# A change to a kernel

A Trainium2 kernel in raw Bass. Each change is traced through the code before it is run; then its result is given, and at the end why.

## The inputs

The reference program's inputs, by name, type and shape:

~~~text
x: float32 [8, 112, 256]
ctx_1024: float32 [8, 375, 256]
mask_Bx1xSxS2_ik1: int32 [8, 1, 112, 375]
L0_attn_Wa_w: float32 [256, 256]
L0_attn_Wa_b: float32 [256]
L0_attn_Wb_w: float32 [256, 256]
L0_attn_Wb_b: float32 [256]
L0_attn_Wo_w: float32 [256, 256]
L0_attn_Wo_b: float32 [256]
L0_attn_C_w: float32 [256, 256]
L0_attn_C_b: float32 [256]
L0_attn_ln_g: float32 [256]
L0_attn_ln_b: float32 [256]
L0_attn_f1_w: float32 [1024, 256]
L0_attn_f1_b: float32 [1024]
L0_attn_f2_w: float32 [256, 1024]
L0_attn_f2_b: float32 [256]
L0_attn_p_w: float32 [256, 256]
L0_attn_p_b: float32 [256]
L0_attn_head_weights: float32 [16]
L0_xattn_Wq: float32 [256, 256]
L0_xattn_bq: float32 [256]
L0_xattn_Wk: float32 [256, 256]
L0_xattn_bk: float32 [256]
L0_xattn_Wv: float32 [256, 256]
L0_xattn_bv: float32 [256]
L0_ffn_w_router: float32 [256, 8]
L0_ffn_w_gating: float32 [256, 8]
L0_ffn_w_gate: float32 [8, 256, 1024]
L0_ffn_w_up: float32 [8, 256, 1024]
L0_ffn_w_down: float32 [8, 1024, 256]
~~~

## The kernel

This version passes the check below. Parts that the changes do not touch are left out, as marked.

~~~python
import concourse.bass as bass
from concourse import mybir
from contextlib import ExitStack
F32 = mybir.dt.float32
F32R = mybir.dt.float32r
I32 = mybir.dt.int32
ALU = mybir.AluOpType
ACT = mybir.ActivationFunctionType
AX = mybir.AxisListType
B, S, D = 8, 112, 256
SK = 375
H, DH = 16, 16
P = 128
KB = D // P
T = B * S
HALF = T // 2
BH = B // 2
FF = 1024
NF = FF // P
E = 8
KT, NK = 125, 3
HH = H // KB
HG = 4
VW = DH + 1
RING = 4
LEAD = RING - 1
LN_EPS = 1e-5
MASKED = -1e30
W_A, W_B, W_O, W_C, W_P, W_Q, W_K, W_V = range(8)
C_A, C_B, C_Q, C_K, C_F1, C_F2 = 0, 2, 4, 6, 8, 16
R_C, R_O, R_HEAD, R_G, R_B, R_P, R_V = range(7)
GATE_SCALE = 10.0 / (1.0 + 1.4901161193847656e-08)
TB = (0, 0, 2, 4, 4, 6, 0, 2)
ZB = (6, 0)
def decoder_layer(nc, x, context, mask, square, ff1, ff2, columns, rows, router, gate, up, down, constants, out):
    ctx = ExitStack()
    with ctx:
        def sb(name, shape, dt=F32, to=ctx):
            return to.enter_context(nc.sbuf_tensor(name, shape, dt))
        def sem(name):
            return ctx.enter_context(nc.semaphore(name))
        xs = sb("xs", [S, B, D])
        xpb = sb("xpb", [S, B, D])
        consts = sb("consts", [P, P + HH])
        cols = sb("cols", [P, 18])
        rowv = sb("rowv", [KT, 7, D])
        wsq = sb("wsq", [P, 8, KB, D])
# ... lines 48 to 56 left out
        qhi = sb("qhi", [P, KB, T], F32R)
        qlo = sb("qlo", [P, KB, T], F32R)
        ident = consts[:, 0:P]
        headmask = consts[:, P:P + HH]
        cw_dram = nc.dram_tensor("cw_dram", (E, T), F32, kind="Internal").ap()
        bank = ctx.enter_context(nc.psum_tensor("bank", [P, 8, 512], F32))
        one = ctx.enter_context(ExitStack())
# ... lines 64 to 79 left out
        one.close()
        two = ctx.enter_context(ExitStack())
        cxt = sb("cxt", [P, 2, KB, SK], to=two)
        khi = sb("khi", [P, 2, KB, SK + 1], F32R, to=two)
        klo = sb("klo", [P, 2, KB, SK + 1], F32R, to=two)
        vs = sb("vs", [KT, 2, NK, H, VW], to=two)
        mask_in = sb("mask_in", [S, 2, SK], I32, to=two)
        mbias = sb("mbias", [S, 2, SK + 1], F32R, to=two)
        some = sb("some", [S, 2, 1], to=two)
        qbh = sb("qbh", [P, 2, KB, HH, S], F32R, to=two)
        qbl = sb("qbl", [P, 2, KB, HH, S], F32R, to=two)
        smax = sb("smax", [S, 2, H], to=two)
        scored = sb("scored", [S, 2, SK], to=two)
        diag = sb("diag", [S, KB, HH, S], F32R, to=two)
        irep = sb("irep", [S, HG, S], F32R, to=two)
        minus = sb("minus", [S, KT + 1], F32R, to=two)
        prob = sb("prob", [KT, KB, NK, HH * S], to=two)
        osum = sb("osum", [S, H], to=two)
        orec = sb("orec", [S, H], to=two)
# ... lines 99 to 135 left out
        p_done, x1_ready, q_done, q_float, q_ready = (
            sem("p_done"), sem("x1_ready"), sem("q_done"), sem("q_float"), sem("q_ready"))
        kv_done, khi_ready, kv_out, mb_ready, mb_some = (
            sem("kv_done"), sem("khi_ready"), sem("kv_out"), sem("mb_ready"), sem("mb_some"))
        qb_ready, s_done, max_ready, diag_ready = (
            sem("qb_ready"), sem("s_done"), sem("max_ready"), sem("diag_ready"))
        st_done, exp_done, pv_done, o_out, o_step = (
            sem("st_done"), sem("exp_done"), sem("pv_done"), sem("o_out"), sem("o_step"))
        att_consts = sem("att_consts")
# ... lines 145 to 147 left out
        w_hi, w_lo, g_done, u_done, silu_ready, h_float, hhi_ready, h_split = map(
            sem, ("w_hi", "w_lo", "g_done", "u_done", "silu_ready", "h_float", "hhi_ready", "h_split"))
        chunk_used, y_out, acc_done, fin_done, fin_out = map(
            sem, ("chunk_used", "y_out", "acc_done", "fin_done", "fin_out"))
        START = ((st_done, 1), (kv_out, 1), (max_ready, 2), (exp_done, 2), (pv_done, 2), (o_out, 1),
                 (diag_ready, 3), (chunk_used, RING), (silu_ready, 1), (h_float, 2), (h_split, 1),
                 (y_out, 1), (acc_done, 1))
        def started(s):
            return sum(n for other, n in START if other is s)
        def at(eng, s, count):
            eng.wait_ge(s, count + started(s))
        def at_all(eng, *counts):
            for s, n in counts:
                at(eng, s, n)
                eng.sem_inc(passed, 1)
        def begin(eng, *sems):
            for s in sems:
                eng.sem_inc(s, started(s))
        def half(b):
            return slice(b * HALF, (b + 1) * HALF)
        def seq(b):
            return slice(b * S, (b + 1) * S)
        def pair(n):
            return bank[:, n:n + 2, 0:HALF]
# ... lines 172 to 174 left out
        def raw_part(slot, what):
            if what < 2:
                return raw[:, slot, what * 4 * D:(what + 1) * 4 * D].rearrange("p (k f) -> p k f", k=KB)
            return raw[:, slot, 8 * D:12 * D].rearrange("p (n d) -> p n d", n=4)
        def raw_chunk(slot, n, what):
            if what < 2:
                return raw_part(slot, what)[:, :, n * P:(n + 1) * P]
            return raw_part(slot, 2)[:, n, :]
        def chunk(w, r, what):
            part = w[:, r, what * 2 * P:(what + 1) * 2 * P]
            return part.rearrange("p (k f) -> p k f", k=KB) if what < 2 else part
        block = ctx.enter_context(nc.Block())
        @block.sync
        def _(sp):
            xv = x.rearrange("s (n b) d -> n s b d", n=2)
            sp.dma_start(xs[:, 0:BH, :], xv[0]).then_inc(in_x[0], 16)
            sp.dma_start(consts[:, :], constants).then_inc(in_consts, 16)
            sp.dma_start(cols[:, :], columns).then_inc(in_consts, 16)
            sp.dma_start(xs[:, BH:B, :], xv[1]).then_inc(in_x[1], 16)
            sp.dma_start(wsq[:, W_A:W_B + 1, :, :], square[:, W_A:W_B + 1, :, :]).then_inc(in_ab, 16)
            sp.dma_start(wsq[:, W_O:W_C + 1, :, :], square[:, W_O:W_C + 1, :, :]).then_inc(in_oc, 16)
            sp.dma_start(rowv[:, :, :], rows.rearrange("r d -> (r d)").partition_broadcast(KT)
                         .rearrange("s (r d) -> s r d", r=7)).then_inc(in_rows, 16)
            sp.dma_start(raw[:, 0, 0:KB * FF], ff1.rearrange("p k f -> p (k f)")).then_inc(in_ff[0], 16)
            sp.dma_start(raw[:, 1, 0:NF * D], ff2.rearrange("p n d -> p (n d)")).then_inc(in_ff[1], 16)
            sp.dma_start(wsq[:, W_P:W_Q + 1, :, :], square[:, W_P:W_Q + 1, :, :]).then_inc(in_pq, 16)
            sp.dma_start(wsq[:, W_K:W_V + 1, :, :], square[:, W_K:W_V + 1, :, :]).then_inc(in_kv, 16)
            sp.dma_start(wrt[:, :, :], router).then_inc(in_router, 16)
            def load_experts(e, s):
                f = slice(s * FF // 2, (s + 1) * FF // 2)
                n = slice(s * NF // 2, (s + 1) * NF // 2)
                sp.dma_start(raw_part(s, 0), gate_v[e, :, :, f]).then_inc(in_w[s], 16)
                sp.dma_start(raw_part(s, 1), up_v[e, :, :, f]).then_inc(in_w[s], 16)
                sp.dma_start(raw_part(s, 2), down_v[e, :, n, :]).then_inc(in_w[s], 16)
            def load_batch(b, s):
                sp.dma_start(cxt[:, s, :, :], context[b]).then_inc(in_ctx[s], 16)
                sp.dma_start(mask_in[:, s, :], mask[b]).then_inc(in_mask[s], 16)
            sp.wait_ge(ffw_hi, 4)
            sp.wait_ge(ffw_lo, 4)
            load_experts(0, 0)
            load_experts(0, 1)
            sp.wait_ge(q_ready, 2)
            load_batch(0, 0)
            load_batch(1, 1)
            with sp.Fori(0, 3) as i:
                for s in range(2):
                    at_all(sp, (kv_done, 5 * (2 * i + s) + 5), (mb_ready, 2 * i + s + 1))
                    load_batch(2 * i + 2 + s, s)
            with sp.Fori(1, E) as e:
                for s in range(2):
                    at_all(sp, (w_hi, 8 * (e - 1) + 4 * s + 4), (w_lo, 8 * (e - 1) + 4 * s + 4))
                    load_experts(e, s)
            ov = out.rearrange("b s d -> s b d")
            for n in range(4):
                sp.wait_ge(fin_out, n + 1)
                sp.dma_start(ov[:, 2 * n:2 * n + 2, :], xs[:, 2 * n:2 * n + 2, :]).then_inc(out_done, 16)
            sp.wait_ge(out_done, 64)
        @block.gpsimd
        def _(pool):
            count = [0]
            def link(ins):
                count[0] += 1
                ins.then_inc(pool_step, 1)
                pool.wait_ge(pool_step, count[0])
            begin(pool, diag_ready, acc_done)
            link(pool.memset(nhalf[:, :], -0.5))
            def rsqrt(ln, h):
                pool.wait_ge(var_ready, 2 * ln + h + 1)
                bs = slice(h * BH, (h + 1) * BH)
                pool.tensor_tensor(rstd[:, ln, bs], var[:, ln, bs], nhalf[:, bs], ALU.pow).then_inc(rstd_ready, 1)
            rsqrt(0, 0)
            rsqrt(0, 1)
            for n, (hi, lo) in enumerate(((w1hi, w1lo), (w2hi, w2lo))):
                for c in range(2):
                    pool.wait_ge(ffw_hi, 2 * n + c + 1)
                    src = raw[:, n, c * FF:(c + 1) * FF]
                    pool.tensor_tensor(lo[:, c, :], src, hi[:, c, :].bitcast(F32), ALU.subtract).then_inc(ffw_lo, 1)
            for ln in (1, 2):
                rsqrt(ln, 0)
                rsqrt(ln, 1)
            def spread(b, s):
                for k in range(KB):
                    for dst, src in ((qbh, qhi), (qbl, qlo)):
                        q = src[:, k, bass.ds(b * S, S)].bitcast(F32).unsqueeze(1).to_broadcast([P, HH, S])
                        m = headmask.unsqueeze(2).to_broadcast([P, HH, S])
                        pool.tensor_tensor(dst[:, s, k, :, :], q, m, ALU.mult).then_inc(qb_ready, 1)
            def diagonals(b, s, first=False):
                for k in range(KB):
                    at(pool, max_ready, H * b + HH * (k + 1))
                    if not first:
                        at(pool, st_done, 6 * (b - 1) + 3 * (k + 1))
                    i = ident[0:S, 0:S].unsqueeze(1).to_broadcast([S, HH, S])
                    m = smax[:, s, k * HH:(k + 1) * HH].unsqueeze(2).to_broadcast([S, HH, S])
                    pool.tensor_tensor(diag[:, k, :, :], i, m, ALU.mult).then_inc(diag_ready, 1)
            pool.wait_ge(q_ready, 2)
            spread(0, 0)
            diagonals(0, 0, True)
            def attend(b, s):
                at(pool, st_done, 6 * b)
                spread(b + 1, 1 - s)
                diagonals(b + 1, 1 - s)
            with pool.Fori(0, 3) as i:
                for s in range(2):
                    attend(2 * i + s, s)
            attend(6, 0)
            def split_low(e, n):
                at(pool, w_hi, 8 * e + n + 1)
                for what in range(3):
                    ins = pool.tensor_tensor(chunk(wlo, n % RING, what), raw_chunk(n // 4, n % 4, what),
                                             chunk(whi, n % RING, what).bitcast(F32), ALU.subtract)
                ins.then_inc(w_lo, 1)
            def accumulate(e):
                for m in range(KB):
                    at(pool, y_out, KB * e + m + 1)
                    at(pool, acc_done, KB * e + m)
                    pool.tensor_tensor(acc[:, m, :], acc[:, m, :], yw[:, m, :], ALU.add).then_inc(acc_done, 1)
            for n in range(LEAD):
                split_low(0, n)
# ... lines 293 to 298 left out
            for n in range(LEAD):
                split_low(1, n)
            def expert(e, more):
                accumulate(e - 1)
                for n in range(LEAD, NF):
                    split_low(e, n)
                if more:
                    for n in range(LEAD):
                        split_low(e + 1, n)
# ... lines 308 to 310 left out
            accumulate(E - 1)
        @block.scalar
        def _(act):
            begin(act, exp_done, silu_ready)
            def turn_out(n, dst):
                act.wait_ge(turned, n + 1)
                act.activation(dst, pair(TB[n]), ACT.Copy).then_inc(turned_out, 1)
            turn_out(0, nT[:, :, half(0)])
            turn_out(1, nT[:, :, half(1)])
            act.wait_ge(in_consts, 32)
            for h in range(2):
                for m in range(KB):
                    act.wait_ge(ab_done, 4 * h + m + 1)
                    act.activation(aT[:, m, half(h)], bank[:, 2 + m, 0:HALF], ACT.Tanh,
                                   bias=cols[:, C_A + m:C_A + m + 1]).then_inc(a_ready, 1)
            for n, hi in enumerate((w1hi, w2hi)):
                act.wait_ge(in_ff[n], 16)
                for c in range(2):
                    act.activation(hi[:, c, :], raw[:, n, c * FF:(c + 1) * FF], ACT.Copy).then_inc(ffw_hi, 1)
            act.wait_ge(h_ready, 4)
            turn_out(2, uT[:, :, half(0)])
            turn_out(3, uT[:, :, half(1)])
            for n in range(NF):
# ... lines 334 to 336 left out
                act.activation(fT[:, n % 2, :].rearrange("p (h t) -> p h t", h=2), pair(2 * (n % 2)), ACT.Gelu,
                               bias=cols[:, C_F1 + n:C_F1 + n + 1]).then_inc(gelu_ready, 1)
            turn_out(4, nT[:, :, half(0)])
            turn_out(5, nT[:, :, half(1)])
            def key_high(b, s, k):
                act.wait_ge(kv_done, 5 * b + k + 1)
                act.activation(khi[:, s, k, 0:SK], bank[:, 7, 0:SK], ACT.Identity,
                               bias=cols[:, C_K + k:C_K + k + 1]).then_inc(khi_ready, 1)
            def exps(b, u):
                k, t = u // NK, u % NK
                at(act, st_done, 6 * b + u + 1)
                at(act, pv_done, 2 * b + k - 1)
                act.activation(prob[:, k, t, :].rearrange("p (g t) -> p g t", g=2),
                               bank[0:KT, 2 + 2 * (u % 2):4 + 2 * (u % 2), 0:HG * S], ACT.Exp).then_inc(exp_done, 1)
            act.wait_ge(q_ready, 2)
            key_high(0, 0, 0)
            key_high(0, 0, 1)
            def attend(b, s, more):
                for u in range(6):
                    exps(b, u)
                    if more and u < 2:
                        key_high(b + 1, 1 - s, u)
            with act.Fori(0, 3) as i:
                for s in range(2):
                    attend(2 * i + s, s, True)
            attend(6, 0, True)
# ... lines 363 to 376 left out
            for j, scale in enumerate((1.0, GATE_SCALE)):
                act.activation(lg[:, :, j, :], lg[:, :, j, :], ACT.Exp, scale=scale).then_inc(soft_exp, 1)
            act.wait_ge(cwT_done, 1)
            act.activation(cwT[:, :].rearrange("e (h t) -> e h t", h=2), bank[0:E, 5:7, 0:HALF], ACT.Copy)\
# ... lines 381 to 386 left out
            def silu(e, n):
                f = 8 * e + n
                act.wait_ge(g_done, f + 1)
                at(act, h_float, f - 1)
                act.activation(sg[:, n % 2, :].rearrange("p (h t) -> p h t", h=2), pair(0), ACT.Silu)\
                   .then_inc(silu_ready, 1)
            def expert(e, more):
                for n in range(NF):
                    silu(e, n)
                    if n < NF - LEAD:
                        split_high(e, n + LEAD)
                    elif more:
                        split_high(e + 1, n + LEAD - NF)
# ... lines 400 to 403 left out
        def _(dve):
            count = [0]
            def did(ins):
                count[0] += 1
                ins.then_inc(dve_step, 1)
            def sync():
                dve.wait_ge(dve_step, count[0])
# ... lines 411 to 421 left out
            def normalize(ln, h, src, dst):
                dve.wait_ge(rstd_ready, 2 * ln + h + 1)
                for b in range(h * BH, (h + 1) * BH):
                    did(dve.tensor_scalar(dst[:, b, :], src[:, b, :], mv[:, ln, b, 0:1], rstd[:, ln, b:b + 1],
                                          ALU.subtract, ALU.mult))
                sync()
# ... lines 428 to 452 left out
                def over(r):
                    return rowv[0:S, r, :].unsqueeze(1).to_broadcast([S, BH, D])
# ... lines 455 to 475 left out
            for n in range(NF):
# ... lines 477 to 481 left out
                dve.tensor_tensor(flo[:, n % 2, :], fT[:, n % 2, :], fhi[:, n % 2, :].bitcast(F32),
                                  ALU.subtract).then_inc(f_split, 1)
            dve.wait_ge(f2_done, NF)
            for m in range(KB):
                dve.scalar_tensor_tensor(hT[:, m, :].rearrange("p (h t) -> p h t", h=2), pair(4 + 2 * m),
                                         cols[:, C_F2 + m:C_F2 + m + 1],
                                         uT[:, m, :].rearrange("p (h t) -> p h t", h=2),
                                         ALU.add, ALU.add).then_inc(v_ready, 1)
            for h in range(2):
                for n in range(2):
# ... lines 492 to 499 left out
            for h in range(2):
                for m in range(KB):
                    dve.wait_ge(q_done, 2 * h + m + 1)
                    dve.tensor_scalar(qf[:, m, half(h)], bank[:, 2 * h + m, 0:HALF], cols[:, C_Q + m:C_Q + m + 1],
                                      float(DH) ** -0.5, ALU.add, ALU.mult).then_inc(q_float, 1)
                dve.wait_ge(q_float, 2 * h + 2)
                did(dve.tensor_copy(qhi[:, :, half(h)], qf[:, :, half(h)]))
                sync()
                dve.tensor_tensor(qlo[:, :, half(h)], qf[:, :, half(h)], qhi[:, :, half(h)].bitcast(F32),
                                  ALU.subtract).then_inc(q_ready, 1)
            dve.wait_ge(q_ready, 2)
            dve.tensor_copy(irep[:, :, :], ident[0:S, 0:S].unsqueeze(1).to_broadcast([S, HG, S])).then_inc(att_consts, 1)
            dve.memset(orec[:, :], -1.0).then_inc(att_consts, 1)
            dve.wait_ge(att_consts, 2)
            dve.tensor_copy(minus[:, :], orec[:, 0:1].to_broadcast([S, KT + 1])).then_inc(att_consts, 1)
            dve.memset(vs[:, :, :, :, DH:VW], 1.0).then_inc(att_consts, 1)
            dve.memset(khi[:, :, :, SK:SK + 1].bitcast(F32), 0.0).then_inc(att_consts, 1)
            def key_low(b, s, k):
                dve.wait_ge(khi_ready, KB * b + k + 1)
                dve.scalar_tensor_tensor(klo[:, s, k, 0:SK], bank[:, 7, 0:SK], cols[:, C_K + k:C_K + k + 1],
                                         khi[:, s, k, 0:SK].bitcast(F32), ALU.add, ALU.subtract).then_inc(kv_out, 1)
            def values(b, s, t):
                dve.wait_ge(kv_done, 5 * b + KB + t + 1)
                dve.tensor_tensor(vs[:, s, t, :, 0:DH], bank[0:KT, 7, 0:D].rearrange("t (h d) -> t h d", h=H),
                                  rowv[:, R_V, :].rearrange("t (h d) -> t h d", h=H), ALU.add).then_inc(kv_out, 1)
            def mask_bias(b, s, loads, first=False):
                dve.wait_ge(in_mask[s], loads)
                if not first:
                    at(dve, st_done, 6 * (b - 1))
                dve.tensor_scalar(mbias[:, s, 0:SK], mask_in[:, s, :], 0.0, MASKED, ALU.is_equal, ALU.mult)\
                   .then_inc(mb_ready, 1)
                dve.wait_ge(mb_ready, b + 1)
                dve.tensor_reduce(some[:, s, :], mbias[:, s, 0:SK].bitcast(F32), AX.X, ALU.max).then_inc(mb_some, 1)
                dve.wait_ge(mb_some, 2 * b + 1)
                dve.tensor_scalar(some[:, s, :], some[:, s, :], -1.0, None, ALU.is_ge).then_inc(mb_some, 1)
            def row_max(b, s, h):
                at_all(dve, (s_done, H * b + h + 1), (max_ready, H * b + h - 1),
                       *([(diag_ready, 2 * b - 2)] if h == 0 else []))
                dve.tensor_tensor_reduce(out=scored[:, h % 2, :], in0=bank[0:S, h % 2, 0:SK],
                                         in1=mbias[:, s, 0:SK].bitcast(F32), scale=1.0, scalar=3 * MASKED,
                                         op0=ALU.add, op1=ALU.max, accum_out=smax[:, s, h:h + 1])\
                   .then_inc(max_ready, 1)
            def output(b, s):
                at(dve, pv_done, 2 * b + 2)
                o = bank[0:S, 6, 0:H * VW].rearrange("s (h v) -> s h v", h=H)
                dve.reciprocal(orec[:, :], o[:, :, DH]).then_inc(o_step, 1)
                dve.wait_ge(o_step, 3 * b + 1)
                dve.tensor_scalar(osum[:, :], orec[:, :], some[:, s, :], None, ALU.mult).then_inc(o_step, 1)
                dve.wait_ge(o_step, 3 * b + 2)
                dve.tensor_tensor(att[:, :, :], o[:, :, 0:DH], osum[:, :].unsqueeze(2).to_broadcast([S, H, DH]),
                                  ALU.mult).then_inc(o_step, 1)
                dve.wait_ge(o_step, 3 * b + 3)
                xb = xs[:, bass.ds(b, 1), :].rearrange("s o d -> s (o d)")
                dve.tensor_tensor(xb, xb, att[:, :, :].rearrange("s h d -> s (h d)"), ALU.add).then_inc(o_out, 1)
            key_low(0, 0, 0)
            key_low(0, 0, 1)
            for t in range(NK):
                values(0, 0, t)
            mask_bias(0, 0, 16, True)
            for h in range(H):
                row_max(0, 0, h)
            def attend(b, s, before, more, loads):
                if more:
                    key_low(b + 1, 1 - s, 0)
                    key_low(b + 1, 1 - s, 1)
                if before:
                    output(b - 1, 1 - s)
                if more:
                    mask_bias(b + 1, 1 - s, loads)
                    values(b + 1, 1 - s, 0)
                    for h in range(H):
                        if h == 5:
                            values(b + 1, 1 - s, 1)
                        if h == 10:
                            values(b + 1, 1 - s, 2)
                        row_max(b + 1, 1 - s, h)
            attend(0, 0, False, True, 16)
            with dve.Fori(0, 3) as i:
                for s in (1, 0):
# ... lines 579 to 587 left out
            for h in range(2):
# ... lines 589 to 591 left out
                dve.tensor_tensor(x3lo[:, :, half(h)], x3T[:, :, half(h)], x3hi[:, :, half(h)].bitcast(F32),
                                  ALU.subtract).then_inc(x3_split, 1)
            dve.wait_ge(lg_done, 1)
            logits = bank[0:S, 4, 0:B * 2 * E].rearrange("s (b j e) -> s b j e", b=B, j=2)
            did(dve.tensor_reduce(lmax[:, :, :], logits, AX.X, ALU.max))
            sync()
            dve.tensor_tensor(lg[:, :, :, :].rearrange("s b j e -> s (b j) e"), logits.rearrange("s b j e -> s (b j) e"),
                              lmax[:, :, :].rearrange("s b j -> s (b j)").unsqueeze(2).to_broadcast([S, 2 * B, E]),
                              ALU.subtract).then_inc(lg_ready, 1)
            dve.wait_ge(soft_exp, 2)
            did(dve.tensor_reduce(lsum[:, :, :], lg[:, :, :, :], AX.X, ALU.add))
# ... lines 603 to 620 left out
            def hidden(e, n):
# ... lines 622 to 631 left out
                dve.tensor_tensor(hlo[:, n % 2, :], hid[:, :], hhi[:, n % 2, :].bitcast(F32),
                                  ALU.subtract).then_inc(h_split, 1)
            def weigh(e, first=False):
                at(dve, chunk_used, 8 * e + 8)
                for m in range(KB):
                    if not first:
                        at(dve, acc_done, KB * (e - 1) + m + 1)
                    dve.tensor_tensor(yw[:, m, :].rearrange("p (h t) -> p h t", h=2), pair(4 + 2 * m),
                                      cwb[:, bass.ds(e, 1), :].rearrange("p o (h t) -> p (o h) t", h=2),
                                      ALU.mult).then_inc(y_out, 1)
            for n in range(NF):
                hidden(0, n)
# ... lines 644 to 649 left out
            for n in range(4):
                dve.wait_ge(fin_done, n + 1)
                dve.tensor_tensor(xs[:, 2 * n:2 * n + 2, :], bank[0:S, n, :].rearrange("s (b d) -> s b d", b=2),
                                  xs[:, 2 * n:2 * n + 2, :], ALU.add).then_inc(fin_out, 1)
        @block.tensor
        def _(pe):
            begin(pe, st_done, pv_done, chunk_used)
            mm = pe.matmul
            def turn(n, src, h):
                for k in range(KB):
                    for b in range(BH):
                        ins = pe.transpose(bank[:, TB[n] + k, b * S:(b + 1) * S],
                                           src[:, h * BH + b, k * P:(k + 1) * P], ident[0:S, 0:S])
                ins.then_inc(turned, 1)
# ... lines 664 to 741 left out
                        ins = mm(bank[:, 2 * h + m, 0:HALF], wsq[:, W_Q, k, m * P:(m + 1) * P], nT[:, k, half(h)],
                                 start=k == 0, stop=k == KB - 1)
                    ins.then_inc(q_done, 1)
            def key_value(b, s, g, loads=None):
                if loads is not None:
                    pe.wait_ge(in_ctx[s], loads)
                at(pe, kv_out, 5 * b + g)
                for k in range(KB):
                    c = cxt[:, s, k, :]
                    if g < KB:
                        ins = mm(bank[:, 7, 0:SK], wsq[:, W_K, k, g * P:(g + 1) * P], c,
                                 start=k == 0, stop=k == KB - 1)
                    else:
                        t = g - KB
                        ins = mm(bank[0:KT, 7, 0:D], c[:, t * KT:(t + 1) * KT], wsq[:, W_V, k, :],
                                 start=k == 0, stop=k == KB - 1)
                ins.then_inc(kv_done, 1)
            def score(b, s, h):
                if h == 0:
                    at(pe, kv_out, 5 * b + 2)
                    pe.wait_ge(qb_ready, 4 * b + 4)
                at(pe, max_ready, H * b + h - 1)
                k, j = h // HH, h % HH
                mm(bank[0:S, h % 2, 0:SK + 1], qbh[:, s, k, j, :], khi[:, s, k, :], start=True, stop=True)\
                    .then_inc(s_done, 1)
            def scores_t(b, s, u):
                k, t = u // NK, u % NK
                at(pe, exp_done, 6 * b + u - 1)
                if t == 0:
                    at(pe, diag_ready, 2 * b + k + 1)
                ks = slice(t * KT, (t + 1) * KT)
                for g in range(2):
                    o = bank[0:KT, 2 + 2 * (u % 2) + g, 0:HG * S]
                    qh = qbh[:, s, k, g * HG:(g + 1) * HG, :].rearrange("p h t -> p (h t)")
                    ql = qbl[:, s, k, g * HG:(g + 1) * HG, :].rearrange("p h t -> p (h t)")
                    dg = diag[:, k, g * HG:(g + 1) * HG, :].rearrange("p h t -> p (h t)")
                    mm(o, khi[:, s, k, ks], qh, start=True, stop=False)
                    mm(o, khi[:, s, k, ks], ql, start=False, stop=False)
                    mm(o, klo[:, s, k, ks], qh, start=False, stop=False)
                    mm(o, mbias[:, s, ks], irep[:, :, :].rearrange("p h t -> p (h t)"), start=False, stop=False)
                    ins = mm(o, minus[:, 0:KT], dg, start=False, stop=True)
                ins.then_inc(st_done, 1)
            def weighted(b, s, k, heads):
                if heads[0] == 0:
                    at(pe, exp_done, 6 * b + 3 * k + 3)
                    if k == 0:
                        at(pe, o_out, b)
                        at(pe, kv_out, 5 * b + 5)
                for j in heads:
                    h = k * HH + j
                    for t in range(NK):
                        ins = mm(bank[0:S, 6, h * VW:(h + 1) * VW], prob[:, k, t, j * S:(j + 1) * S],
                                 vs[:, s, t, h, :], start=t == 0, stop=t == NK - 1)
                if heads[-1] == HH - 1:
                    ins.then_inc(pv_done, 1)
            pe.wait_ge(in_kv, 16)
            pe.wait_ge(q_ready, 2)
            for g in range(5):
                key_value(0, 0, g, 16 if g == 0 else None)
            pe.wait_ge(att_consts, 5)
            pe.wait_ge(mb_ready, 1)
            for h in range(H):
                score(0, 0, h)
            def attend(b, s, before, more, loads):
                for u in range(6):
                    scores_t(b, s, u)
                    if u < 2 and before:
                        weighted(b - 1, 1 - s, 1, range(4 * u, 4 * u + 4))
                    if u >= 3:
                        weighted(b, s, 0, ((0, 1, 2), (3, 4, 5), (6, 7))[u - 3])
                    if more and u < 5:
                        key_value(b + 1, 1 - s, u, loads if u == 0 else None)
                    if more and u >= 3:
                        for h in ((0, 1, 2, 3, 4), (5, 6, 7, 8, 9), (10, 11, 12, 13, 14, 15))[u - 3]:
                            score(b + 1, 1 - s, h)
            attend(0, 0, False, True, 16)
            with pe.Fori(0, 3) as i:
                for s in (1, 0):
# ... lines 820 to 882 left out
def kernel(**inputs):
# ... lines 884 to 886 left out
    def get(name):
        return np.asarray(inputs[name])
    def block1(name):
        return get("L0_attn_" + name)
    def in_blocks(w):
        return w.reshape(-1, P, w.shape[1]).transpose(1, 0, 2)
# ... lines 893 to 896 left out
        block1("Wa_b"), block1("Wb_b"), get("L0_xattn_bq"), get("L0_xattn_bk"), block1("f1_b"), block1("f2_b"))], axis=1)
    rows = np.stack([block1("C_b"), block1("Wo_b"), np.repeat(block1("head_weights"), DH), block1("ln_g"),
                     block1("ln_b"), block1("p_b"), get("L0_xattn_bv")])
    heads = (np.arange(P)[:, None] // DH == np.arange(HH)[None, :])
    arrays = {
        "x": get("x").transpose(1, 0, 2),
        "context": get("ctx_1024").transpose(0, 2, 1).reshape(B, KB, P, SK).transpose(0, 2, 1, 3),
# ... lines 904 to 910 left out
        "gate": get("L0_ffn_w_gate"),
        "up": get("L0_ffn_w_up"),
        "down": get("L0_ffn_w_down"),
        "constants": np.concatenate([np.eye(P), heads], axis=1).astype(np.float32),
    }
    arrays = {n: np.ascontiguousarray(a) for n, a in arrays.items()}
    nc = bacc.Bacc("TRN2", target_bir_lowering=False, num_devices=1)
    args = [nc.dram_tensor(n, a.shape, mybir.dt.from_np(a.dtype), kind="ExternalInput").ap() for n, a in arrays.items()]
    y = nc.dram_tensor("y", (B, S, D), F32, kind="ExternalOutput").ap()
# ... lines 920 to 923 left out
~~~

## The check

Each version is built for the chip and then run in the instruction-level simulator with its race detector on. The run must end, and the outputs must be finite and agree with the reference within bounds. A version can fail by a data race, a semaphore race, a deadlock, NaN or inf, wrong values, a read of memory that it has not written, or a refusal by the build. The simulator fills memory that was never written with NaN and refuses most reads of bytes that still belong to an earlier tile.

## Change 1, to the kernel above

~~~diff
--- before.py
+++ after.py
@@ -21,6 +21,9 @@
 KT, NK = 125, 3
 HH = H // KB
 HG = 4
+NG = H // HG
+GP = HG * DH
+MR = S + HH
 VW = DH + 1
 RING = 4
 LEAD = RING - 1
@@ -31,6 +34,7 @@
 R_C, R_O, R_HEAD, R_G, R_B, R_P, R_V = range(7)
 GATE_SCALE = 10.0 / (1.0 + 1.4901161193847656e-08)
 TB = (0, 0, 2, 4, 4, 6, 0, 2)
+HEADS_AT = ((), (0, 1, 2), (3, 4, 5), (6, 7, 8), (9, 10, 11), (12, 13, 14, 15))
 ZB = (6, 0)
 def decoder_layer(nc, x, context, mask, square, ff1, ff2, columns, rows, router, gate, up, down, constants, out):
     ctx = ExitStack()
@@ -41,7 +45,7 @@
             return ctx.enter_context(nc.semaphore(name))
         xs = sb("xs", [S, B, D])
         xpb = sb("xpb", [S, B, D])
-        consts = sb("consts", [P, P + HH])
+        consts = sb("consts", [P, P + HG + HH])
         cols = sb("cols", [P, 18])
         rowv = sb("rowv", [KT, 7, D])
         wsq = sb("wsq", [P, 8, KB, D])
@@ -57,7 +61,8 @@
         qhi = sb("qhi", [P, KB, T], F32R)
         qlo = sb("qlo", [P, KB, T], F32R)
         ident = consts[:, 0:P]
-        headmask = consts[:, P:P + HH]
+        headmask = consts[:, P:P + HG]
+        rowmask = consts[:, P + HG:P + HG + HH]
         cw_dram = nc.dram_tensor("cw_dram", (E, T), F32, kind="Internal").ap()
         bank = ctx.enter_context(nc.psum_tensor("bank", [P, 8, 512], F32))
         one = ctx.enter_context(ExitStack())
@@ -80,19 +85,18 @@
         one.close()
         two = ctx.enter_context(ExitStack())
         cxt = sb("cxt", [P, 2, KB, SK], to=two)
-        khi = sb("khi", [P, 2, KB, SK + 1], F32R, to=two)
-        klo = sb("klo", [P, 2, KB, SK + 1], F32R, to=two)
+        keys = sb("keys", [P, 2, NG, SK + 1], F32R, to=two)
+        qboth = sb("qboth", [P, 2, NG, S], to=two)
+        qbh = sb("qbh", [P, 2, NG, HG, S], F32R, to=two)
+        qbl = sb("qbl", [P, 2, NG, HG, S], F32R, to=two)
         vs = sb("vs", [KT, 2, NK, H, VW], to=two)
         mask_in = sb("mask_in", [S, 2, SK], I32, to=two)
-        mbias = sb("mbias", [S, 2, SK + 1], F32R, to=two)
+        mbias = sb("mbias", [MR, 2, SK + 1], F32R, to=two)
         some = sb("some", [S, 2, 1], to=two)
-        qbh = sb("qbh", [P, 2, KB, HH, S], F32R, to=two)
-        qbl = sb("qbl", [P, 2, KB, HH, S], F32R, to=two)
-        smax = sb("smax", [S, 2, H], to=two)
+        smax = sb("smax", [S, KB, MR], to=two)
         scored = sb("scored", [S, 2, SK], to=two)
-        diag = sb("diag", [S, KB, HH, S], F32R, to=two)
-        irep = sb("irep", [S, HG, S], F32R, to=two)
-        minus = sb("minus", [S, KT + 1], F32R, to=two)
+        smaxT = sb("smaxT", [MR, KB, S], to=two)
+        weighed = sb("weighed", [MR, KB, HH, S], F32R, to=two)
         prob = sb("prob", [KT, KB, NK, HH * S], to=two)
         osum = sb("osum", [S, H], to=two)
         orec = sb("orec", [S, H], to=two)
@@ -137,8 +141,9 @@
             sem("p_done"), sem("x1_ready"), sem("q_done"), sem("q_float"), sem("q_ready"))
         kv_done, khi_ready, kv_out, mb_ready, mb_some = (
             sem("kv_done"), sem("khi_ready"), sem("kv_out"), sem("mb_ready"), sem("mb_some"))
-        qb_ready, s_done, max_ready, diag_ready = (
-            sem("qb_ready"), sem("s_done"), sem("max_ready"), sem("diag_ready"))
+        qboth_ready, qb_ready, s_done, max_ready = (
+            sem("qboth_ready"), sem("qb_ready"), sem("s_done"), sem("max_ready"))
+        maxT_done, maxT_out, weighed_ready = sem("maxT_done"), sem("maxT_out"), sem("weighed_ready")
         st_done, exp_done, pv_done, o_out, o_step = (
             sem("st_done"), sem("exp_done"), sem("pv_done"), sem("o_out"), sem("o_step"))
         att_consts = sem("att_consts")
@@ -150,7 +155,7 @@
         chunk_used, y_out, acc_done, fin_done, fin_out = map(
             sem, ("chunk_used", "y_out", "acc_done", "fin_done", "fin_out"))
         START = ((st_done, 1), (kv_out, 1), (max_ready, 2), (exp_done, 2), (pv_done, 2), (o_out, 1),
-                 (diag_ready, 3), (chunk_used, RING), (silu_ready, 1), (h_float, 2), (h_split, 1),
+                 (qb_ready, 1), (maxT_done, 1), (maxT_out, 2), (weighed_ready, 2), (chunk_used, RING), (silu_ready, 1), (h_float, 2), (h_split, 1),
                  (y_out, 1), (acc_done, 1))
         def started(s):
             return sum(n for other, n in START if other is s)
@@ -236,7 +241,7 @@
                 count[0] += 1
                 ins.then_inc(pool_step, 1)
                 pool.wait_ge(pool_step, count[0])
-            begin(pool, diag_ready, acc_done)
+            begin(pool, qb_ready, weighed_ready, acc_done)
             link(pool.memset(nhalf[:, :], -0.5))
             def rsqrt(ln, h):
                 pool.wait_ge(var_ready, 2 * ln + h + 1)
@@ -253,26 +258,26 @@
                 rsqrt(ln, 0)
                 rsqrt(ln, 1)
             def spread(b, s):
+                pool.wait_ge(qboth_ready, b + 1)
+                for part, dst in enumerate((qbh, qbl)):
+                    for g in range(NG):
+                        q = qboth[:, part, g, :].unsqueeze(1).to_broadcast([P, HG, S])
+                        m = headmask.unsqueeze(2).to_broadcast([P, HG, S])
+                        pool.tensor_tensor(dst[:, s, g, :, :], q, m, ALU.mult).then_inc(qb_ready, 1)
+            def weigh_rows(b, first=False):
                 for k in range(KB):
-                    for dst, src in ((qbh, qhi), (qbl, qlo)):
-                        q = src[:, k, bass.ds(b * S, S)].bitcast(F32).unsqueeze(1).to_broadcast([P, HH, S])
-                        m = headmask.unsqueeze(2).to_broadcast([P, HH, S])
-                        pool.tensor_tensor(dst[:, s, k, :, :], q, m, ALU.mult).then_inc(qb_ready, 1)
-            def diagonals(b, s, first=False):
-                for k in range(KB):
-                    at(pool, max_ready, H * b + HH * (k + 1))
+                    at(pool, maxT_out, 2 * b + k + 1)
                     if not first:
                         at(pool, st_done, 6 * (b - 1) + 3 * (k + 1))
-                    i = ident[0:S, 0:S].unsqueeze(1).to_broadcast([S, HH, S])
-                    m = smax[:, s, k * HH:(k + 1) * HH].unsqueeze(2).to_broadcast([S, HH, S])
-                    pool.tensor_tensor(diag[:, k, :, :], i, m, ALU.mult).then_inc(diag_ready, 1)
-            pool.wait_ge(q_ready, 2)
+                    i = smaxT[:, k, :].unsqueeze(1).to_broadcast([MR, HH, S])
+                    m = rowmask[0:MR, :].unsqueeze(2).to_broadcast([MR, HH, S])
+                    pool.tensor_tensor(weighed[:, k, :, :], i, m, ALU.mult).then_inc(weighed_ready, 1)
             spread(0, 0)
-            diagonals(0, 0, True)
+            weigh_rows(0, True)
             def attend(b, s):
                 at(pool, st_done, 6 * b)
                 spread(b + 1, 1 - s)
-                diagonals(b + 1, 1 - s)
+                weigh_rows(b + 1)
             with pool.Fori(0, 3) as i:
                 for s in range(2):
                     attend(2 * i + s, s)
@@ -311,7 +316,7 @@
             accumulate(E - 1)
         @block.scalar
         def _(act):
-            begin(act, exp_done, silu_ready)
+            begin(act, exp_done, maxT_out, silu_ready)
             def turn_out(n, dst):
                 act.wait_ge(turned, n + 1)
                 act.activation(dst, pair(TB[n]), ACT.Copy).then_inc(turned_out, 1)
@@ -338,10 +343,27 @@
                                bias=cols[:, C_F1 + n:C_F1 + n + 1]).then_inc(gelu_ready, 1)
             turn_out(4, nT[:, :, half(0)])
             turn_out(5, nT[:, :, half(1)])
+            def both(b):
+                at(act, qb_ready, 2 * NG * b)
+                bs = bass.ds(b * S, S)
+                for part, src in enumerate((qhi, qlo)):
+                    for rows in (slice(0, GP), slice(GP, P)):
+                        for i in range(2):
+                            own = slice(i * GP, (i + 1) * GP)
+                            ins = act.activation(qboth[rows, part, i:NG:2, :], src[own, :, bs].bitcast(F32), ACT.Copy)
+                ins.then_inc(qboth_ready, 1)
             def key_high(b, s, k):
                 act.wait_ge(kv_done, 5 * b + k + 1)
-                act.activation(khi[:, s, k, 0:SK], bank[:, 7, 0:SK], ACT.Identity,
-                               bias=cols[:, C_K + k:C_K + k + 1]).then_inc(khi_ready, 1)
+                for i in range(2):
+                    own = slice(i * GP, (i + 1) * GP)
+                    ins = act.activation(keys[own, s, 2 * k + i, 0:SK], bank[own, 7, 0:SK], ACT.Identity,
+                                         bias=cols[own, C_K + k:C_K + k + 1])
+                ins.then_inc(khi_ready, 1)
+            def max_out(b, k):
+                at(act, maxT_done, 2 * b + k + 1)
+                at(act, weighed_ready, 2 * b + k - 1)
+                act.activation(smaxT[:, k, :], bank[0:MR, 6, H * VW + k * S:H * VW + (k + 1) * S], ACT.Copy)\
+                   .then_inc(maxT_out, 1)
             def exps(b, u):
                 k, t = u // NK, u % NK
                 at(act, st_done, 6 * b + u + 1)
@@ -349,13 +371,21 @@
                 act.activation(prob[:, k, t, :].rearrange("p (g t) -> p g t", g=2),
                                bank[0:KT, 2 + 2 * (u % 2):4 + 2 * (u % 2), 0:HG * S], ACT.Exp).then_inc(exp_done, 1)
             act.wait_ge(q_ready, 2)
+            both(0)
             key_high(0, 0, 0)
             key_high(0, 0, 1)
+            max_out(0, 0)
             def attend(b, s, more):
+                if more:
+                    both(b + 1)
                 for u in range(6):
                     exps(b, u)
+                    if u == 0:
+                        max_out(b, 1)
                     if more and u < 2:
                         key_high(b + 1, 1 - s, u)
+                    if more and u == 4:
+                        max_out(b + 1, 0)
             with act.Fori(0, 3) as i:
                 for s in range(2):
                     attend(2 * i + s, s, True)
@@ -508,16 +538,19 @@
                 dve.tensor_tensor(qlo[:, :, half(h)], qf[:, :, half(h)], qhi[:, :, half(h)].bitcast(F32),
                                   ALU.subtract).then_inc(q_ready, 1)
             dve.wait_ge(q_ready, 2)
-            dve.tensor_copy(irep[:, :, :], ident[0:S, 0:S].unsqueeze(1).to_broadcast([S, HG, S])).then_inc(att_consts, 1)
-            dve.memset(orec[:, :], -1.0).then_inc(att_consts, 1)
-            dve.wait_ge(att_consts, 2)
-            dve.tensor_copy(minus[:, :], orec[:, 0:1].to_broadcast([S, KT + 1])).then_inc(att_consts, 1)
+            dve.tensor_copy(smax[:, :, 0:S], ident[0:S, 0:S].unsqueeze(1).to_broadcast([S, KB, S]))\
+               .then_inc(att_consts, 1)
+            dve.memset(mbias[96:MR, :, :].bitcast(F32), -1.0).then_inc(att_consts, 1)
             dve.memset(vs[:, :, :, :, DH:VW], 1.0).then_inc(att_consts, 1)
-            dve.memset(khi[:, :, :, SK:SK + 1].bitcast(F32), 0.0).then_inc(att_consts, 1)
+            dve.memset(keys[:, :, :, SK:SK + 1].bitcast(F32), 0.0).then_inc(att_consts, 1)
             def key_low(b, s, k):
                 dve.wait_ge(khi_ready, KB * b + k + 1)
-                dve.scalar_tensor_tensor(klo[:, s, k, 0:SK], bank[:, 7, 0:SK], cols[:, C_K + k:C_K + k + 1],
-                                         khi[:, s, k, 0:SK].bitcast(F32), ALU.add, ALU.subtract).then_inc(kv_out, 1)
+                for i in range(2):
+                    own, other = slice(i * GP, (i + 1) * GP), slice((1 - i) * GP, (2 - i) * GP)
+                    ins = dve.scalar_tensor_tensor(
+                        keys[other, s, 2 * k + i, 0:SK], bank[own, 7, 0:SK], cols[own, C_K + k:C_K + k + 1],
+                        keys[own, s, 2 * k + i, 0:SK].bitcast(F32), ALU.add, ALU.subtract)
+                ins.then_inc(kv_out, 1)
             def values(b, s, t):
                 dve.wait_ge(kv_done, 5 * b + KB + t + 1)
                 dve.tensor_tensor(vs[:, s, t, :, 0:DH], bank[0:KT, 7, 0:D].rearrange("t (h d) -> t h d", h=H),
@@ -526,18 +559,19 @@
                 dve.wait_ge(in_mask[s], loads)
                 if not first:
                     at(dve, st_done, 6 * (b - 1))
-                dve.tensor_scalar(mbias[:, s, 0:SK], mask_in[:, s, :], 0.0, MASKED, ALU.is_equal, ALU.mult)\
+                dve.tensor_scalar(mbias[0:S, s, 0:SK], mask_in[:, s, :], 0.0, MASKED, ALU.is_equal, ALU.mult)\
                    .then_inc(mb_ready, 1)
                 dve.wait_ge(mb_ready, b + 1)
-                dve.tensor_reduce(some[:, s, :], mbias[:, s, 0:SK].bitcast(F32), AX.X, ALU.max).then_inc(mb_some, 1)
+                dve.tensor_reduce(some[:, s, :], mbias[0:S, s, 0:SK].bitcast(F32), AX.X, ALU.max).then_inc(mb_some, 1)
                 dve.wait_ge(mb_some, 2 * b + 1)
                 dve.tensor_scalar(some[:, s, :], some[:, s, :], -1.0, None, ALU.is_ge).then_inc(mb_some, 1)
             def row_max(b, s, h):
                 at_all(dve, (s_done, H * b + h + 1), (max_ready, H * b + h - 1),
-                       *([(diag_ready, 2 * b - 2)] if h == 0 else []))
+                       *([(maxT_done, 2 * b)] if h == 0 else []))
                 dve.tensor_tensor_reduce(out=scored[:, h % 2, :], in0=bank[0:S, h % 2, 0:SK],
-                                         in1=mbias[:, s, 0:SK].bitcast(F32), scale=1.0, scalar=3 * MASKED,
-                                         op0=ALU.add, op1=ALU.max, accum_out=smax[:, s, h:h + 1])\
+                                         in1=mbias[0:S, s, 0:SK].bitcast(F32), scale=1.0, scalar=3 * MASKED,
+                                         op0=ALU.add, op1=ALU.max,
+                                         accum_out=smax[:, h // HH, S + h % HH:S + h % HH + 1])\
                    .then_inc(max_ready, 1)
             def output(b, s):
                 at(dve, pv_done, 2 * b + 2)
@@ -555,24 +589,25 @@
             key_low(0, 0, 1)
             for t in range(NK):
                 values(0, 0, t)
+            dve.wait_ge(att_consts, 4)
             mask_bias(0, 0, 16, True)
             for h in range(H):
                 row_max(0, 0, h)
             def attend(b, s, before, more, loads):
                 if more:
+                    mask_bias(b + 1, 1 - s, loads)
                     key_low(b + 1, 1 - s, 0)
                     key_low(b + 1, 1 - s, 1)
-                if before:
+                if more:
+                    for h in range(H):
+                        row_max(b + 1, 1 - s, h)
+                        if h == HEADS_AT[1][-1] and before:
+                            output(b - 1, 1 - s)
+                        for t in range(NK):
+                            if h == HEADS_AT[2 + t][-1]:
+                                values(b + 1, 1 - s, t)
+                elif before:
                     output(b - 1, 1 - s)
-                if more:
-                    mask_bias(b + 1, 1 - s, loads)
-                    values(b + 1, 1 - s, 0)
-                    for h in range(H):
-                        if h == 5:
-                            values(b + 1, 1 - s, 1)
-                        if h == 10:
-                            values(b + 1, 1 - s, 2)
-                        row_max(b + 1, 1 - s, h)
             attend(0, 0, False, True, 16)
             with dve.Fori(0, 3) as i:
                 for s in (1, 0):
@@ -653,7 +688,7 @@
                                   xs[:, 2 * n:2 * n + 2, :], ALU.add).then_inc(fin_out, 1)
         @block.tensor
         def _(pe):
-            begin(pe, st_done, pv_done, chunk_used)
+            begin(pe, st_done, pv_done, maxT_done, chunk_used)
             mm = pe.matmul
             def turn(n, src, h):
                 for k in range(KB):
@@ -757,29 +792,34 @@
                                  start=k == 0, stop=k == KB - 1)
                 ins.then_inc(kv_done, 1)
             def score(b, s, h):
-                if h == 0:
-                    at(pe, kv_out, 5 * b + 2)
-                    pe.wait_ge(qb_ready, 4 * b + 4)
+                if h % HH == 0:
+                    at(pe, kv_out, 5 * b + 1 + h // HH)
+                if h % HG == 0:
+                    at(pe, qb_ready, 2 * NG * b + h // HG + 1)
                 at(pe, max_ready, H * b + h - 1)
-                k, j = h // HH, h % HH
-                mm(bank[0:S, h % 2, 0:SK + 1], qbh[:, s, k, j, :], khi[:, s, k, :], start=True, stop=True)\
+                g, j = h // HG, h % HG
+                mm(bank[0:S, h % 2, 0:SK + 1], qbh[:, s, g, j, :], keys[:, s, g, :], start=True, stop=True)\
                     .then_inc(s_done, 1)
+            def turn_max(b, k):
+                at(pe, max_ready, H * b + HH * (k + 1))
+                at(pe, maxT_out, 2 * b + k - 1)
+                pe.transpose(bank[0:MR, 6, H * VW + k * S:H * VW + (k + 1) * S], smax[:, k, :], ident[0:S, 0:S])\
+                  .then_inc(maxT_done, 1)
             def scores_t(b, s, u):
                 k, t = u // NK, u % NK
                 at(pe, exp_done, 6 * b + u - 1)
                 if t == 0:
-                    at(pe, diag_ready, 2 * b + k + 1)
+                    at(pe, weighed_ready, 2 * b + k + 1)
+                if u == 0:
+                    at(pe, qb_ready, 2 * NG * (b + 1))
                 ks = slice(t * KT, (t + 1) * KT)
-                for g in range(2):
-                    o = bank[0:KT, 2 + 2 * (u % 2) + g, 0:HG * S]
-                    qh = qbh[:, s, k, g * HG:(g + 1) * HG, :].rearrange("p h t -> p (h t)")
-                    ql = qbl[:, s, k, g * HG:(g + 1) * HG, :].rearrange("p h t -> p (h t)")
-                    dg = diag[:, k, g * HG:(g + 1) * HG, :].rearrange("p h t -> p (h t)")
-                    mm(o, khi[:, s, k, ks], qh, start=True, stop=False)
-                    mm(o, khi[:, s, k, ks], ql, start=False, stop=False)
-                    mm(o, klo[:, s, k, ks], qh, start=False, stop=False)
-                    mm(o, mbias[:, s, ks], irep[:, :, :].rearrange("p h t -> p (h t)"), start=False, stop=False)
-                    ins = mm(o, minus[:, 0:KT], dg, start=False, stop=True)
+                for i in range(2):
+                    o = bank[0:KT, 2 + 2 * (u % 2) + i, 0:HG * S]
+                    g = 2 * k + i
+                    mm(o, keys[:, s, g, ks], qbh[:, s, g, :, :].rearrange("p h t -> p (h t)"), start=True, stop=False)
+                    mm(o, keys[:, s, g, ks], qbl[:, s, g, :, :].rearrange("p h t -> p (h t)"), start=False, stop=False)
+                    ins = mm(o, mbias[:, s, ks],
+                             weighed[:, k, i * HG:(i + 1) * HG, :].rearrange("p h t -> p (h t)"), start=False, stop=True)
                 ins.then_inc(st_done, 1)
             def weighted(b, s, k, heads):
                 if heads[0] == 0:
@@ -798,22 +838,27 @@
             pe.wait_ge(q_ready, 2)
             for g in range(5):
                 key_value(0, 0, g, 16 if g == 0 else None)
-            pe.wait_ge(att_consts, 5)
+            pe.wait_ge(att_consts, 4)
             pe.wait_ge(mb_ready, 1)
             for h in range(H):
                 score(0, 0, h)
+            turn_max(0, 0)
             def attend(b, s, before, more, loads):
                 for u in range(6):
                     scores_t(b, s, u)
+                    if u == 0:
+                        turn_max(b, 1)
+                    if more:
+                        for h in HEADS_AT[u]:
+                            score(b + 1, 1 - s, h)
                     if u < 2 and before:
                         weighted(b - 1, 1 - s, 1, range(4 * u, 4 * u + 4))
                     if u >= 3:
                         weighted(b, s, 0, ((0, 1, 2), (3, 4, 5), (6, 7))[u - 3])
                     if more and u < 5:
                         key_value(b + 1, 1 - s, u, loads if u == 0 else None)
-                    if more and u >= 3:
-                        for h in ((0, 1, 2, 3, 4), (5, 6, 7, 8, 9), (10, 11, 12, 13, 14, 15))[u - 3]:
-                            score(b + 1, 1 - s, h)
+                    if more and u == 4:
+                        turn_max(b + 1, 0)
             attend(0, 0, False, True, 16)
             with pe.Fori(0, 3) as i:
                 for s in (1, 0):
@@ -897,7 +942,8 @@
         block1("Wa_b"), block1("Wb_b"), get("L0_xattn_bq"), get("L0_xattn_bk"), block1("f1_b"), block1("f2_b"))], axis=1)
     rows = np.stack([block1("C_b"), block1("Wo_b"), np.repeat(block1("head_weights"), DH), block1("ln_g"),
                      block1("ln_b"), block1("p_b"), get("L0_xattn_bv")])
-    heads = (np.arange(P)[:, None] // DH == np.arange(HH)[None, :])
+    heads = np.arange(P)[:, None] // DH % HG == np.arange(HG)[None, :]
+    maxima = (np.arange(P)[:, None] < S) | (np.arange(P)[:, None] - S == np.arange(HH)[None, :])
     arrays = {
         "x": get("x").transpose(1, 0, 2),
         "context": get("ctx_1024").transpose(0, 2, 1).reshape(B, KB, P, SK).transpose(0, 2, 1, 3),
@@ -911,7 +957,7 @@
         "gate": get("L0_ffn_w_gate"),
         "up": get("L0_ffn_w_up"),
         "down": get("L0_ffn_w_down"),
-        "constants": np.concatenate([np.eye(P), heads], axis=1).astype(np.float32),
+        "constants": np.concatenate([np.eye(P), heads, maxima], axis=1).astype(np.float32),
     }
     arrays = {n: np.ascontiguousarray(a) for n, a in arrays.items()}
     nc = bacc.Bacc("TRN2", target_bir_lowering=False, num_devices=1)
~~~

### Trace

1. The hunks in order.
 - Constants: NG=4, GP=64, MR=120, HEADS_AT. `consts` grows to 140 columns with `headmask` (4) and `rowmask` (8).
 - Buffers: `keys`, `qboth`, `smaxT` and `weighed` replace khi/klo/diag/irep/minus. `mbias` has 120 rows, and `smax` is [112,2,120].
 - Semaphores: qboth_ready, and maxT_done, maxT_out and weighed_ready with START offsets.
 - Pool: `spread` from `qboth`, and `weigh_rows`.
 - ACT: `both`, split `key_high`, and `max_out` reading bank 6.
 - DVE: new initialisers, split `key_low`, `row_max` into `smax`, and `attend` reordered.
 - PE: `score` by groups, `turn_max` into bank 6, three matmuls per group, scores spread over u.
 - Host: `heads` and `maxima`.

2. Space. Old and new key buffers both take 12032 bytes, qbh and qbl keep their size, and diag and weighed are both 7168. Additions are qboth 3584, smaxT 896, smax +832 and consts +16. Removals are irep 1792 and minus 504. Growth is about 3 KiB and the total cannot be formed from the printed lines.

3. Algebra. Group g=2k+i holds heads 4g..4g+3. `qboth[rows, part, i:NG:2, :]` has shape [64,2,112], equal to `src[own, :, bs]`, and fills both partition halves. `keys[own]` holds high parts and `keys[other]` low parts, so one K=128 matmul gives khi·q + klo·q. The head mask `p//16 % 4` selects the same head in both halves. The values are right.

4. Row terms. `smax` columns 0..111 are identity and 112..119 the eight maxima. The transpose [112,120] to [120,112] uses a 112×112 identity. `weighed` keeps rows below 112 for every j and row 112+j only for j. With `mbias` rows 112..119 at -1, the product is mask minus maximum. `memset(mbias[96:MR]...)` touches rows 96..111 too, but `dve.wait_ge(att_consts, 4)` precedes the first mask_bias, so those rows are rewritten after it. The four increments (smax, mbias, vs, keys) match both waits for 4.

5. Operand legality. Starts are 0, 64 and 96. `key_low` takes one PSUM tensor, one SBUF tensor and an SBUF pointer in the same half. Pool touches only SBUF (`smaxT`, not the bank). PSUM bank 6 columns: H*VW=272, then 272..383 and 384..495, under 512. All legal.

6. Could the counts deadlock? b=0: `spread(0,0)` needs qboth_ready 1 from `both(0)`. Scores run, `turn_max(0,0)` needs max_ready 8+2, and maxT_done reaches 2. `max_out(0,0)` waits 0+1+1=2, then maxT_out reaches 3, and `weigh_rows(0)` k=0 waits 1+2=3. PE u=0 needs weighed_ready 1+2=3 and qb_ready 8+1=9, both reachable. `turn_max(0,1)` needs maxT_out 0+2. ACT takes it after exps(0,0), and Pool k=1 follows. Middle, b=3: `both(4)` waits qb_ready 32, which is spread(3), already issued before weigh_rows(3). Score of heads 0-2 at u=1 needs kv_out 5·4+1, from key_value(4,0) at u=0. Head 8 at u=3 needs 5·4+2, from g=1 at u=1. g=3 at u=3 needs values 0, placed after head 5. g=4 needs values 1, after head 8. Weighted at u=3 needs o_out 3, from output(2) after head 2, and pv_done 6 comes at u=1. Last: attend(6) makes everything for batch 7, and with `more` false only turn_max(7,1) and max_out(7,1) remain, feeding weigh_rows(7). No cycle.

7. Buffer reuse. `smaxT[:,k]` is rewritten after weighed_ready 2b+k-1, its previous reader. `weighed[:,k]` waits st_done 6(b-1)+3(k+1). `smax` is rewritten after maxT_done 2b. `qboth` waits 8b spreads. `keys` of the other slot is written after kv_done of the next batch, behind scores_t(b,0) on PE, and the Trainium skill's page "TensorE: Matmul & The Clock Gate" says matmuls complete in program order. `vs` slot 1-s is written after head 5, while output(b-1), which waits pv_done, sits after head 2. These close.

8. `some`. Was the order of mask_bias and output load-bearing? Before, `output(b - 1, 1 - s)` ran ahead of `mask_bias(b + 1, 1 - s, loads)`. Now mask_bias comes first and output follows head 2. Both use `some[:, 1-s]`. At b=1, s=1: batch 2 writes `some[:,0,:]`, and then output(0) reads it. The flag is 1 unless a row is wholly masked, so batch 0 would use batch 2's flags. Both are ordered on DVE by mb_some only in part: output waits o_step, and its reader comes many DVE instructions later with row_max waits on max_ready between. This is a logic error that shows only if an input mask has a fully masked row, which the printed host lines do not reveal.

9. Bank 6. Who else uses it while ACT reads? PE at u=0 of batch b≥1 issues `turn_max(b, 1)`, then, `HEADS_AT[0]` being empty, `weighted(b-1, 1-s, 1, range(0,4))`. That one waits exp_done 6(b-1)+6, met already: `scores_t(b,0)` waits 6b-1, and the last exp of batch b-1 precedes everything ACT does for b. Its matmuls write `bank[0:S, 6, 136..203]`.

10. ACT, meanwhile: exps(b,0), then `at(act, maxT_done, 2*b+2)`, then a read of `bank[0:MR, 6, 384:496]`. For b=1 PE finishes the transpose (maxT_done=1+4=5) and goes on with twelve matmuls into bank 6, while ACT is released by that same 5. Does any wait on PE name that read? `turn_max` waits maxT_out 2b+k-1, the previous use only, and `weighted` waits exp_done, o_out and kv_out, none of which is incremented by this max_out. Nothing orders the two.

11. Are disjoint columns enough? The Trainium skill's "PSUM — Partial Sum Buffer" says a TensorE write and a ScalarE read in one bank × 32-partition quadrant at once raise PSUM_COLLISION, disjoint columns included. Rows 0..111 and 0..119 share all four quadrants. In attention the old code used bank 6 only with pv_done and o_out between PE and DVE, so it was exclusive; this exclusivity is gone.

12. The same opens at u=5: after `turn_max(b+1, 0)` at u=4, `weighted(b, s, 0, (6, 7))` writes bank 6 with max_out(b+1,0) perhaps unfinished. Scores in between give time but no order. Accumulation itself is safe: each head's three matmuls are adjacent, so a transpose clearing the bits hurts no open group.

13. Weighing. The bank 6 conflict exists from batch 1 on every input and is nearly certain to overlap in time, since one semaphore releases both sides. The `some` reuse needs a fully masked row and would show only in outputs at the end. The algebra, counts and shapes otherwise hold. The forecast is a PSUM bank conflict between PE's weighted writes and ACT's `max_out`; the remaining doubt is whether the detector treats disjoint columns as a conflict.

Verdict before the run: it fails with a data race (chance of passing: 24 in 100).

### Result

The version deadlocked.

~~~text
DeadlockException: Deadlock detected!
simulate(): machine quiescent with 33 timeline(s) still parked — deadlock:
  core 0 I-111: parked on SemWait { wait: SyncWait { sync_type: semaphore, id: 146, ant_name: Some("kv_done"), wait_mode: sem_ge_reg, wait_value: None, wait_reg: Some("SP_tmp_108") }, receive_overhead_ns: 0 }
  core 0 I-1330: parked on SemWait { wait: SyncWait { sync_type: semaphore, id: 147, ant_name: Some("khi_ready"), wait_mode: sem_ge_imm, wait_value: Some(4), wait_reg: None }, receive_overhead_ns: 7 }
  core 0 I-249: parked on SemWait { wait: SyncWait { sync_type: semaphore, id: 156, ant_name: Some("maxT_out"), wait_mode: sem_ge_reg, wait_value: None, wait_reg: Some("Pool_tmp_245") }, receive_overhead_ns: 8 }
  core 0 I-2533: parked on SemWait { wait: SyncWait { sync_type: semaphore, id: 154, ant_name: Some("max_ready"), wait_mode: sem_ge_imm, wait_value: Some(19), wait_reg: None }, receive_overhead_ns: 29 }
[cut]
~~~

## Trying a fix

DVE's wait `khi_ready` >= 4 is `key_low(1, 1, 1)`: 2·1+1+1. PE's `max_ready` >= 19 is `score(1, 1, 2)`: 16+2-1, plus the start 2, so it wants `row_max` of head 0. DVE runs that only after both `key_low` calls. The second needs `key_high` 1, hence `key_value` g=1, which PE issues at u=1 after heads 0-2: a cycle. Moving the scores to u=1 set it off; step 6 missed DVE's order. `key_low` 1 must follow head 2, before `values`, preserving `kv_out` order. PE's order may stay. The same reordering left two other slips: step 8's `some`, cured by computing the flags after `output`, and bank 6 in steps 9-12, cured by `maxT_out` waits before `weighted`.

~~~diff
--- before.py
+++ after.py
@@ -563,4 +563,5 @@
                    .then_inc(mb_ready, 1)
                 dve.wait_ge(mb_ready, b + 1)
+            def row_flags(b, s):
                 dve.tensor_reduce(some[:, s, :], mbias[0:S, s, 0:SK].bitcast(F32), AX.X, ALU.max).then_inc(mb_some, 1)
                 dve.wait_ge(mb_some, 2 * b + 1)
@@ -592,4 +593,5 @@
             dve.wait_ge(att_consts, 4)
             mask_bias(0, 0, 16, True)
+            row_flags(0, 0)
             for h in range(H):
                 row_max(0, 0, h)
@@ -598,10 +600,12 @@
                     mask_bias(b + 1, 1 - s, loads)
                     key_low(b + 1, 1 - s, 0)
-                    key_low(b + 1, 1 - s, 1)
                 if more:
                     for h in range(H):
                         row_max(b + 1, 1 - s, h)
-                        if h == HEADS_AT[1][-1] and before:
-                            output(b - 1, 1 - s)
+                        if h == HEADS_AT[1][-1]:
+                            if before:
+                                output(b - 1, 1 - s)
+                            row_flags(b + 1, 1 - s)
+                            key_low(b + 1, 1 - s, 1)
                         for t in range(NK):
                             if h == HEADS_AT[2 + t][-1]:
@@ -852,4 +856,8 @@
                         for h in HEADS_AT[u]:
                             score(b + 1, 1 - s, h)
+                    if u == 0 and before:
+                        at(pe, maxT_out, 2 * b + 2)
+                    if u == 5 and more:
+                        at(pe, maxT_out, 2 * b + 3)
                     if u < 2 and before:
                         weighted(b - 1, 1 - s, 1, range(4 * u, 4 * u + 4))
~~~

PE now gets maxima for heads 0-2, issues g=1, and DVE then releases g=2 through `kv_out`. Head 8 comes at u=3, after `key_low` 1. The new waits count `max_out(b, 1)` and `max_out(b + 1, 0)`, which ACT reaches without the `weighted` call held behind them. `some` is rewritten only after `output` waits on `o_step`. No buffer grows. What remains is a hidden race or a left-out call of the moved functions; a pass is more likely than not. Chance of passing: 77 in 100.

The patched version passed the check.

The pass confirms that the reordering of `key_low` breaks the cycle; the patched version was not run on a chip. It cures the deadlock and keeps the scores spread over u. The `row_flags` and `maxT_out` hunks rest on the code, as no run tested them alone. The new waits give up the overlap of `weighted` with ACT's read of bank 6. No further place to mend shows in the printed lines. Two sentences of the try go too far. `key_low` 1 need not follow head 2: `score(1, 1, 2)` waits only for `row_max` of head 0, so any place after head 0 and before `values` 0 breaks the cycle. The bank 6 conflict did not come from the reordering but from `turn_max` and `max_out`, which put the transposed maxima into the bank that `weighted` writes.

## Why change 1 failed

The deciding rule comes from the code: each engine's stream stops at its `wait_ge`, so work queued behind a wait cannot satisfy it. Before the change PE issued `key_value` g=0 to 2 at u=0 to 2 and the scores only from u=3, so both key halves could be finished before any score waited for DVE. The cycle uses no simulator-only rule, so a chip would hang too (not run).

The trace in hindsight. Step 6 went wrong. It found "Score of heads 0-2 at u=1 needs kv_out 5·4+1" and concluded "No cycle". It checked the producers of `kv_out` but not the `max_ready` wait in `score` against DVE's order in `attend`. Step 13's closing words that the counts "otherwise hold" repeat the error.

Step 13 dates the bank 6 conflict "from batch 1", yet step 12's case already arises at b=0, u=5. The deadlock at u=1 of that batch precedes both, so neither was reached.

Step 9's "met already" does not follow: `scores_t(b,0)` waits for one exp fewer, 6b-1 against 6b, and ACT issues `max_out(b,0)` and both `key_high` calls of batch b before the last exp of batch b-1. The conflict still stands, because `max_out(b, 1)` does follow that exp. By the PSUM page that hazard is real in the failing version. In the patched version `weighted` waits for `maxT_out` first; whether the check would have flagged the conflict was not shown. Step 13's "one semaphore releases both sides" is false: `maxT_done` releases ACT, not PE, while that `weighted` call waits for `exp_done`, so the overlap was possible but not shown to be nearly certain.

Step 8's `some` reuse is a true fault. It would show only if the fully-masked flags differ between the two batches. The patched version writes the flags after `output(b - 1, 1 - s)`.

To carry over. When a change spreads work over finer steps on one engine, whether or not it reorders the consumer on another, write both issue orders side by side for one trip. Follow every wait of each moved call, slot-release waits such as `max_ready` included, back to a producer that is not queued behind it.
